# A change to a kernel

A Trainium2 kernel in raw Bass. Each change is traced through the code before it is run; then its result is given, and at the end why.

## The inputs

From the reference program:

~~~python
kernel_name = 'mk_decoder_postln_d1_seqx_r4_e0d5b6'
~~~

The reference program's inputs, by name, type and shape:

~~~text
x: float32 [2, 1024, 256]
ctx_1024: float32 [2, 77, 256]
mask_BxSxS2_ik1: int32 [2, 1024, 77]
L0_attn_Wq: float32 [256, 256]
L0_attn_Wk: float32 [256, 256]
L0_attn_Wv: float32 [256, 256]
L0_xattn_Wq: float32 [256, 256]
L0_xattn_bq: float32 [256]
L0_xattn_Wk: float32 [256, 256]
L0_xattn_bk: float32 [256]
L0_xattn_Wv: float32 [256, 256]
L0_xattn_bv: float32 [256]
L0_xattn_Wo: float32 [256, 256]
L0_xattn_bo: float32 [256]
L0_ffn_Wg: float32 [256, 8]
L0_ffn_bg: float32 [8]
L0_ffn_W1: float32 [8, 256, 512]
L0_ffn_b1: float32 [8, 512]
L0_ffn_W2: float32 [8, 512, 256]
L0_ffn_b2: float32 [8, 256]
L0_ffn_gamma: float32 [256]
L0_ffn_beta: float32 [256]
~~~

## The kernel

This version passes the check below. Parts that the changes do not touch are left out, as marked.

~~~python
from contextlib import ExitStack
import concourse.bass as bass
from concourse import mybir
ALU = mybir.AluOpType
ACT = mybir.ActivationFunctionType
AX_X = mybir.AxisListType.X
F32 = mybir.dt.float32
BF16 = mybir.dt.bfloat16
I32 = mybir.dt.int32
U32 = mybir.dt.uint32
P = 128
B, S, D = 2, 1024, 256
# ... lines 13 to 15 left out
NT = B * S // P
# ... lines 17 to 55 left out
HT = NT // 2
# ... lines 57 to 62 left out
def build(nc, t):
    with ExitStack() as ctx:
# ... lines 65 to 81 left out
        before = sb("before", [P, P])
# ... lines 83 to 104 left out
        spot = sb("spot", [P, HT, NE])
        spots = sb("spots", [P, 2, HT, NE])
# ... lines 107 to 109 left out
        fill = sb("fill", [P, NE, 8])
# ... lines 111 to 177 left out
        yg = sb("yg", [P, HT, 2, D])
# ... lines 179 to 196 left out
        chain, root_wanted, root_done = map(sem, ("chain", "root_wanted", "root_done"))
# ... lines 198 to 215 left out
        chosen_done, ranks_ready, row_done, tab_done = map(sem, ("chosen_done", "ranks_ready", "row_done", "tab_done"))
# ... lines 217 to 221 left out
        yg_loaded = [sem(f"yg_loaded{i}") for i in range(HT)]
# ... lines 223 to 232 left out
        RANKS = [bank[3][:, c:c + (HT + 1) * NE].rearrange("p (n e) -> p n e", e=NE) for c in (FREE, 128)]
# ... lines 234 to 243 left out
        def _(sp):
# ... lines 245 to 322 left out
            def load_block(m):
                h, i = m // HB, m % HB
                if i == 0:
                    sp.wait_ge(scattered[h], 16 * 2 * HT)
# ... lines 327 to 358 left out
        def _(pe):
# ... lines 360 to 452 left out
            def turn_x1(g):
# ... lines 454 to 457 left out
                elif g == 1:
                    pe.wait_ge(o_normed, UNITS + 1)
                elif g > 1:
# ... lines 461 to 471 left out
            def scores2(n, half):
# ... lines 473 to 475 left out
                if half == 0:
# ... lines 477 to 480 left out
                    elif n == 11:
                        pe.wait_ge(logits_taken, 1)
                    elif n == NT - 1:
# ... lines 484 to 539 left out
            def logits2(g):
# ... lines 541 to 543 left out
                elif g:
# ... lines 545 to 550 left out
            def rank(g):
# ... lines 552 to 557 left out
                for i in range(4):
                    n = 4 * (g % 2) + i
                    pe.matmul(RANKS[h][:, n, :], before16[:, :], chosen[:, 4 * g + i, :], start=(n == 0), stop=True, skip_group_check=True)
                    later = chosen[:, 4 * g + i:4 * g + i + 1, :].to_broadcast([P, HT - n, NE])
                    mm = pe.matmul(RANKS[h][:, n + 1:HT + 1, :], ones16[:, :], later, start=(n == 0), stop=True, skip_group_check=True)
# ... lines 563 to 574 left out
            def unit(it, k, last):
                u = it * 4 + k
                def ahead(i):
                    if i < STEPS:
                        scores(u, k, i)
                    elif not (last and k == 3):
# ... lines 581 to 597 left out
                for m in range(KT):
# ... lines 599 to 612 left out
                    if last and k == 3:
                        if m == 0:
                            turn_x1(0)
                        elif m == 1:
# ... lines 617 to 619 left out
                        elif m in START2:
# ... lines 621 to 700 left out
            for m in range(BLOCKS):
# ... lines 702 to 708 left out
                elif m == 3:
                    logits2(TG - 1)
                elif m == 5:
# ... lines 712 to 714 left out
        def _(dve):
# ... lines 716 to 788 left out
            def add_attention(tiles):
                marks = {}
                for n in list(tiles) + [None]:
# ... lines 792 to 841 left out
            def top_two(g):
                tiles = slice(4 * g, 4 * g + 4)
                dve.wait_ge(logits_ready, g + 1)
                dve.tensor_tensor(logits[:, tiles, :], LOGITS[g].rearrange("p (n e) -> p n e", e=NE),
# ... lines 846 to 853 left out
                link(dve.tensor_copy(topf[:, tiles, :], topi[:, tiles, :]))
                for j in range(2):
                    pk = dve.tensor_tensor(pick[:, j, tiles, :], iota[:, 0:NE].rearrange("p (o e) -> p o e", o=1).to_broadcast([P, 4, NE]),
                                           topf[:, tiles, j:j + 1].to_broadcast([P, 4, NE]), ALU.is_equal)
                link(pk)
                dve.tensor_tensor(chosen[:, tiles, :], pick[:, 0, tiles, :], pick[:, 1, tiles, :], ALU.add).then_inc(chosen_done, 1)
            def place(h):
                tiles = slice(HT * h, HT * h + HT)
                count, ends, starts = (blocks[:, i, :] for i in range(3))
                total = RANKS[h][:, HT, :]
                dve.wait_ge(ranks_ready, 2 * h + 2)
                link(dve.tensor_tensor(fill[:, :, :], total.rearrange("p (e o) -> p e o", o=1).to_broadcast([P, NE, 8]),
                                       efull[:, :].rearrange("p (o j) -> p o j", o=1).to_broadcast([P, NE, 8]), ALU.is_gt))
                link(dve.tensor_reduce(count, fill[:, :, :], AX_X, ALU.add))
                link(dve.tensor_tensor(fill[:, :, :], upto[:, :, :], count.rearrange("p (o e) -> p o e", o=1).to_broadcast([P, NE, NE]), ALU.mult))
                link(dve.tensor_reduce(ends, fill[:, :, :], AX_X, ALU.add))
                link(dve.tensor_tensor(starts, ends, count, ALU.subtract))
                link(dve.scalar_tensor_tensor(spot[:, :, :], starts.rearrange("p (o e) -> p o e", o=1).to_broadcast([P, HT, NE]), float(P),
                                              RANKS[h][:, 0:HT, :], ALU.mult, ALU.add))
                for j in range(2):
                    ml = dve.tensor_tensor(spots[:, j, :, :], pick[:, j, tiles, :], spot[:, :, :], ALU.mult)
                link(ml)
                link(dve.tensor_reduce(rowf[:, :, tiles], spots[:, :, :, :], AX_X, ALU.add))
                dve.tensor_copy(rowof[:, :, tiles], rowf[:, :, tiles]).then_inc(row_done, 1)
                link(dve.tensor_tensor(past[:, :, :], ends[:, 0:NE - 1].rearrange("p (o e) -> p o e", o=1).to_broadcast([P, HB, NE - 1]),
                                       iota[:, 0:HB].rearrange("p (i o) -> p i o", o=1).to_broadcast([P, HB, NE - 1]), ALU.is_le))
                link(dve.tensor_reduce(table[:, :], past[:, :, :], AX_X, ALU.add))
                dve.tensor_copy(tab[:, h, :], table[:, :]).then_inc(tab_done, 1)
                dve.tensor_tensor(gw[:, tiles, 0], top[:, tiles, 1], top[:, tiles, 0], ALU.subtract).then_inc(gap_done, 1)
            def weigh(h):
                tiles = slice(HT * h, HT * h + HT)
                dve.wait_ge(gap_exp, h + 1)
                link(dve.tensor_scalar(gw[:, tiles, 3], gw[:, tiles, 1], 1.0, None, ALU.add))
                link(dve.reciprocal(gw[:, tiles, 2], gw[:, tiles, 3]))
                link(dve.tensor_tensor(gw[:, tiles, 3], gw[:, tiles, 1], gw[:, tiles, 2], ALU.mult))
# ... lines 889 to 897 left out
                dve.wait_ge(hh_done, m + 1)
                dve.tensor_tensor(hl[:, m % 2, :, :], hid[:, m % 2, :, :], hh[:, m % 2, :, :], ALU.subtract).then_inc(hl_done, 1)
            def keep_y(m):
                h, i = m // HB, m % HB
                e = dve.value_load(tab[0:1, h, i:i + 1], min_val=0, max_val=NE - 1)
                dve.wait_ge(y_ready, m + 1)
                if m == 0:
                    dve.wait_ge(b2_loaded, 16)
                if m >= YB:
                    dve.wait_ge(ys_stored[m % YB], 16 * (m // YB))
                dve.tensor_tensor(ysb[:, m % YB, :], bank[Y_BANK[m % 2]][:, 0:D],
                                  b2[:, bass.ds(e, 1), :].rearrange("p o d -> p (o d)"), ALU.add).then_inc(y_done, 1)
            def mix(g):
                h = g // 2
                for n in range(4 * g, 4 * g + 4):
                    dve.wait_ge(yg_loaded[n % HT], 32 * h + 32)
                    ins = dve.scalar_tensor_tensor(acc[:, n, :], yg[:, n % HT, 0, :], gw[:, n, 2:3], xres[:, n, :], ALU.mult, ALU.add)
                link(ins)
                for n in range(4 * g, 4 * g + 4):
                    ins = dve.scalar_tensor_tensor(acc[:, n, :], yg[:, n % HT, 1, :], gw[:, n, 3:4], acc[:, n, :], ALU.mult, ALU.add)
                ins.then_inc(mixed, 1)
                dve.wait_ge(mixed, g + 1)
                group_stats(g)
            def normalise(u):
                sums = bank[7].rearrange("p (q j c) -> p q j c", q=4, c=VW)
                dve.wait_ge(o_turned, u + 2)
                dve.reciprocal(rden[:, :].rearrange("p (q j) -> p q j", q=4), sums[:, :, :, HD]).then_inc(o_recip, 1)
                dve.wait_ge(o_recip, u + 1)
                inv = rden[:, :].rearrange("p (q j o) -> p q j o", q=4, o=1).to_broadcast([P, 4, GH, HD])
                dst = attn[:, u // 4, u % 4, :, :].rearrange("p q (j d) -> p q j d", d=HD)
                dve.tensor_tensor(dst, sums[:, :, :, 0:HD], inv, ALU.mult).then_inc(o_normed, 1)
            def unit(it, k, last):
                u = it * 4 + k
                if last and k == 3:
                    normalise(u - 1)
                else:
                    for p in range(AHEAD, 16):
                        reduce_max(u + 1, k + 1, p)
                        if p == AHEAD + 2 and u:
                            normalise(u - 1)
                    negate(u + 1, k + 1)
                if last and k == 2:
                    keep_negrows(u + 1, k + 1)
                elif not (last and k == 3):
                    for p in range(AHEAD):
                        reduce_max(u + 2, k + 2, p)
                        if p == 0:
                            keep_negrows(u + 1, k + 1)
                if last and k == 3:
                    dve.wait_ge(mask_step, MASK_STEPS)
                    take(0)
                    take(1)
                    sum_probs(0)
                    take(2)
                    norm_x1(1)
                    sum_probs(1)
                if last and k == 2:
                    dve.wait_ge(loaded["late_loaded"], 16 * LATE)
                    dve.wait_ge(v_done, V_JOBS)
                    dve.wait_ge(o_normed, 2 * KT // 2 + 1)
                    link(add_attention(range(KT)))
                    moments(0, KT)
                    norm_x1(0)
            for it in range(3):
                for k in range(4):
                    unit(it, k, False)
            for k in range(4):
                unit(3, k, True)
            normalise(UNITS - 1)
            for n in range(NT):
                g, i = n // 4, n % 4
                for m in DIVIDED[i]:
                    if 1 < n + m < NT:
                        sum_probs(n + m)
                if n == 4:
                    root_moments(KT, NT)
                    norm_x1(2)
                if i == 0 and g:
                    bn = residual2(g - 1)
                if n + FAR < NT:
# ... lines 978 to 984 stand in the diff
                    if n == 3:
                        link(bn)
                        start_moments(KT, NT)
                if i == 3 and g == 1:
                    norm_x1(3)
                if n - 1 in NORM2:
                    j = NORM2.index(n - 1)
                    root_moments(4 * j, 4 * j + 4)
                    norm_x2(j)
                if n in NORM2:
                    j = NORM2.index(n)
                    link(bn)
                    start_moments(4 * j, 4 * j + 4)
                if i == 3 and g:
                    low_x2(g - 1)
            top_two(TG - 2)
            bn = residual2(TG - 1)
            link(bn)
            start_moments(NT - 4, NT)
            def group_stats(g):
                for n in range(4 * g, 4 * g + 4):
                    dve.bn_stats(stats[:, n, :], acc[:, n, :]).then_inc(stat_done, 1)
            def await_moments(k, g):
                if g < TG - 1:
                    dve.wait_ge(mom_done, MOMENTS.index((k, g)) + 1)
                else:
                    dve.wait_ge(stat_done, 4 * ORDER.index((k, g)) + 4)
                    moments(4 * g, 4 * g + 4)
            def first_norm(g):
                await_moments(0, g)
                dve.wait_ge(xb_done, g + 1)
                tiles = range(4 * g, 4 * g + 4)
                for n in tiles:
                    ins = dve.scalar_tensor_tensor(acc[:, n, :], acc[:, n, :], lnv[:, MEAN, n:n + 1], rows["gamma"][:, :], ALU.subtract, ALU.mult)
                link(ins)
                for n in tiles:
                    ins = dve.scalar_tensor_tensor(acc[:, n, :], acc[:, n, :], lnv[:, RSTD, n:n + 1], xres[:, n, :], ALU.mult, ALU.add)
                link(ins)
                group_stats(g)
            def last_norm(g):
                await_moments(1, g)
                for n in range(4 * g, 4 * g + 4):
                    dve.tensor_scalar(acc[:, n, :], acc[:, n, :], lnv[:, MEAN, n:n + 1], lnv[:, RSTD, n:n + 1],
                                      ALU.subtract, ALU.mult).then_inc(last_done, 1)
            for m in range(BLOCKS):
                split_hidden(m)
                if m:
                    keep_y(m - 1)
                if m == 0:
                    root_moments(NT - 4, NT)
                    norm_x2(TG - 1)
                    weigh(0)
                elif m == 3:
                    low_x2(TG - 1)
                elif m == 4:
                    top_two(TG - 1)
                elif m == 6:
                    place(1)
                elif m == 8:
                    weigh(1)
                for g in range(2):
                    if m == MIX[g]:
                        mix(g)
                    if m == FIRST[g]:
                        first_norm(g)
            keep_y(BLOCKS - 1)
            for g in (2, 3):
                mix(g)
            for g in (2, 3):
                first_norm(g)
            last_norm(TG - 1)
        @block.scalar
        def _(act):
            def high(n):
                act.wait_ge(qk_ready, n + 1)
                if n >= 3:
                    act.wait_ge(parts_stored[n % 3], 48 * (n // 3))
                act.activation(parts[:, n % 3, 0, :], bank[QK_BANK[n]], ACT.Copy).then_inc(hi_done, 1)
            def keep_values(m):
                act.wait_ge(v_ready, m + 1)
                g, pair = m // 2, m % 2
                for i in range(2):
                    tile = 4 * g + 2 * pair + i
                    b, kt = tile // KT, tile % KT
                    cp = act.activation(v_all[:, b * NG:(b + 1) * NG, kt, :, 0:HD],
                                        bank[V_BANK[m]][:, i * D:(i + 1) * D].rearrange("p (g j d) -> p g j d", g=NG, d=HD), ACT.Copy)
                cp.then_inc(v_done, 1)
            soon = [(w_in[n][:, :, :], t[n].rearrange("(c p) n -> p c n", p=P)) for n in ("cwk", "cwv")]
            soon += [(ctxT[:, :, :], t["ctxT"].rearrange("(c p) n -> p c n", p=P)),
                     (block8[:, :], t["block8"]), (iota[:, :], t["iota"]),
                     (cbq[:, :], t["cbq"].rearrange("(h p) -> p h", p=P)), (cbk[:, :], t["cbk"].rearrange("(h p) -> p h", p=P)),
                     (wg[:, :, :], t["wg"].rearrange("(c p) n -> p c n", p=P)),
                     (bg[:, :], t["bg"].rearrange("(o n) -> o n", o=1).to_broadcast([P, NE]))]
            soon += [(rows[n][:, :], t[n].rearrange("(o n) -> o n", o=1).to_broadcast([P, D])) for n in ("cbv", "cbo", "gamma", "beta")]
            assert len(soon) == SOON
            with nc.allow_non_contiguous_dma(reason="small bias vectors go over the partitions"):
# ... lines 1081 to 1149 left out
            def unit(it, k, last):
                u = it * 4 + k
                for i in range(2, STEPS):
                    exps(u, k, i)
                    if last and k == 3:
                        if i == 5:
                            keep_x1T(0)
                        elif i == 9:
                            keep_q2(0)
                        elif i == 4 * START2[1] + 5:
                            exp2(0)
                        elif i == 4 * START2[2] + 5:
# ... lines 1162 to 1202 left out
            def exp_gap(h):
                act.wait_ge(gap_done, h + 1)
                act.activation(gw[:, HT * h:HT * h + HT, 1], gw[:, HT * h:HT * h + HT, 0], ACT.Exp).then_inc(gap_exp, 1)
# ... lines 1206 to 1214 left out
            for m in range(BLOCKS):
# ... lines 1216 to 1220 left out
                elif m == 7:
# ... lines 1222 to 1226 left out
        @block.gpsimd
        def _(pool):
            pool.memset(v_all[:, :, :, :, HD:HD + 1], 1.0).then_inc(v_zeroed, 1)
            pool.wait_ge(v_zeroed, 1)
            pool.memset(v_all[:, :, :, :, HD + 1:VW], 0.0).then_inc(v_zeroed, 1)
            pool.wait_ge(v_zeroed, 2)
            for i in range(2):
                pool.memset(kstack[i][MAXROW:P, :, :], 1.0).then_inc(ones_set, 1)
                pool.wait_ge(ones_set, i + 1)
            pool.memset(zeros[:, :], 0.0).then_inc(zeros_set, 1)
            pool.memset(credit[:, 0:1], 0.0).then_inc(max_taken, 2)
            pool.wait_ge(max_taken, 2)
            pool.memset(credit[:, 1:2], 0.0).then_inc(probs_ready, 2)
            pool.wait_ge(probs_ready, 2)
            pool.memset(credit[:, 2:3], 0.0).then_inc(probs_used, PR)
            pool.wait_ge(probs_used, PR)
            pool.wait_ge(loaded["const_loaded"], 16)
            pool.tensor_copy(ident16[:, :], ident[:, :]).then_inc(ones_set, 1)
            for i, (s_, k_) in enumerate(((o_copied, 1), (o_turned, 1), (o_normed, 1))):
                pool.wait_ge(ones_set, 3 + i)
                pool.memset(credit[:, 3:4], 0.0).then_inc(s_, k_)
                pool.wait_ge(s_, k_)
                pool.memset(credit[:, 4:5], 0.0).then_inc(ones_set, 1)
            count = [0]
            def step(ins):
                ins.then_inc(mask_step, 1)
                count[0] += 1
                pool.wait_ge(mask_step, count[0])
            step(pool.memset(one[:, :], 1.0))
            step(pool.memset(power[:, :], -0.5))
            step(pool.memset(vbd[:, :, :, :, :], 0.0))
            pool.memset(ones16[:, :], 1.0).then_inc(constants_done, 1)
            pool.memset(credit[:, 5:6], 0.0).then_inc(v2_zeroed, 1)
            pool.wait_ge(loaded["late_loaded"], 16 * LATE)
            pool.tensor_copy(before16[:, :], before[:, :]).then_inc(constants_done, 1)
            step(pool.tensor_scalar(cap[:, :, :], maski[:, :, :], 0.0, -NO_CAP, ALU.is_equal, ALU.mult))
            step(pool.tensor_scalar(cap[:, :, :], cap[:, :, :], NO_CAP, MASKED, ALU.add, ALU.add))
            pool.wait_ge(k2_done, 1)
            for b in range(B):
                for half in range(2):
                    step(pool.tensor_tensor(kbd[:, b, half, :, :],
                                            k2T[:, half, b * SC:(b + 1) * SC].rearrange("p (o s) -> p o s", o=1).to_broadcast([P, 8, SC]),
                                            block8[:, :].rearrange("p (h o) -> p h o", o=1).to_broadcast([P, 8, SC]), ALU.mult))
            assert count[0] == MASK_STEPS
            def fill_sorted(h, i):
                lo, hi = i * HB // FILLS, (i + 1) * HB // FILLS
                pool.dma_start(xs[h].rearrange("(p r) c -> p r c", p=P)[:, lo:hi, :],
                               zeros[:, :].bitcast(BF16)[:, 0:2 * D].rearrange("p (o c) -> p o c", o=1).to_broadcast([P, hi - lo, 2 * D])).then_inc(filled[h], 16)
            WEIGHTS = ((w1raw, w1two, t["w1"].rearrange("e (c p) f -> e p c f", p=P), w1d),
                       (w2raw, w2two, t["w2"].rearrange("e (c p) f -> e p c f", p=P), w2d))
            def fetch_weights(e, k):
                raw, two, src, dst = WEIGHTS[k]
                pool.dma_start(raw[:, :].rearrange("p (c f) -> p c f", c=src.shape[2]), src[e]).then_inc(w_fetched[k], 16)
            def split_weights(e, k):
                raw, two, src, dst = WEIGHTS[k]
                m = 2 * e + k
                pool.wait_ge(w_fetched[k], 16 * e + 16)
                if e:
                    pool.wait_ge(w_stored[k], 16 * e)
                pool.tensor_copy(two[:, 0, :], raw[:, :]).then_inc(w_split, 1)
                pool.wait_ge(w_split, 2 * m + 1)
                pool.tensor_tensor(two[:, 1, :], raw[:, :], two[:, 0, :], ALU.subtract).then_inc(w_split, 1)
                pool.wait_ge(w_split, 2 * m + 2)
                pool.dma_start(dst[:, e, :], two[:, :, :].rearrange("p h n -> p (h n)")).then_inc(w_stored[k], 16)
            pool.wait_ge(v_done, V_JOBS)
            pool.wait_ge(qk_ready, QK_JOBS)
            pool.wait_ge(zeros_set, 1)
            for k in range(2):
                fetch_weights(0, k)
            for e in range(NE):
                fill_sorted(e // FILLS, e % FILLS)
                for k in range(2):
                    split_weights(e, k)
                    if e + 1 < NE:
                        fetch_weights(e + 1, k)
            for h in range(2):
                pool.wait_ge(filled[h], 16 * FILLS)
            def root(k, lo, hi):
                pool.wait_ge(root_wanted, k)
                pool.tensor_tensor(lnv[:, 5, lo:hi], lnv[:, 1, lo:hi], power[:, lo:hi], ALU.pow).then_inc(root_done, 1)
# ... lines 1307 to 1316 stand in the diff
            def over_heads(v):
                return v.rearrange("p (h o) -> p h o", o=1).to_broadcast([P, H, SC])
            def shift(n):
                pool.wait_ge(s2_max, n + 1)
                sc = sc2[:, n % SR, :, :]
                pool.tensor_tensor(sc, sc, over_heads(max2[:, n % SR, :]), ALU.subtract).then_inc(s2_shifted, 1)
            def divide(n):
                pool.wait_ge(s2_recip, n + 1)
                sc = sc2[:, n % SR, :, :]
                pool.tensor_tensor(sc, sc, over_heads(inv2[:, n % SR, :]), ALU.mult).then_inc(p2_done, 1)
            root(1, 0, KT)
            for n in range(4):
                add_bias2(n)
            shift(0)
            shift(1)
            divide(0)
            shift(2)
            divide(1)
            for n in range(NT):
                g, i = n // 4, n % 4
                for m in DIVIDED[i]:
                    if 1 < n + m < NT:
                        divide(n + m)
                if n + FAR < NT:
                    shift(n + FAR)
                if n == 3:
                    root(2, KT, NT)
                if n in NORM2:
                    j = NORM2.index(n)
# ... lines 1346 to 1353 stand in the diff
                for i in range(HT):
                    n = HT * h + i
                    if h and i % 4 == 0:
                        pool.wait_ge(mixed, i // 4 + 1)
                    for j in range(2):
                        pool.indirect_dma_start(yg[:, i, j, :], None, ys[h], bass.IndirectOffsetOnAxis(ap=rowof[:, j, n:n + 1], axis=0)).then_inc(yg_loaded[i], 16)
            def add_beta(g):
                pool.wait_ge(mixed, g + 1)
# ... lines 1362 to 1369 stand in the diff
                ins.then_inc(pool_chain, 1)
                links[0] += 1
                pool.wait_ge(pool_chain, links[0])
            def moments(k, g):
                lo, hi = 4 * g, 4 * g + 4
                mean, var, rstd, a, b, root_ = (lnv[:, i, lo:hi] for i in range(6))
                me, ve, mo, vo = (stats[:, lo:hi, i] for i in (1, 2, 4, 5))
                pool.wait_ge(stat_done, 4 * ORDER.index((k, g)) + 4)
                link(pool.tensor_tensor(mean, me, mo, ALU.add))
                link(pool.tensor_tensor(a, me, mo, ALU.subtract))
                link(pool.tensor_tensor(b, ve, vo, ALU.add))
                link(pool.tensor_scalar(mean, mean, 0.5, None, ALU.mult))
                link(pool.tensor_tensor(a, a, a, ALU.mult))
                link(pool.tensor_scalar(b, b, 1.0 / D, EPS, ALU.mult, ALU.add))
                link(pool.tensor_scalar(a, a, 0.25, None, ALU.mult))
                link(pool.tensor_tensor(var, a, b, ALU.add))
                link(pool.tensor_tensor(root_, var, power[:, lo:hi], ALU.pow))
                link(pool.tensor_tensor(a, root_, root_, ALU.mult))
                link(pool.tensor_tensor(a, a, var, ALU.mult))
                link(pool.tensor_scalar(a, a, -0.5, 1.5, ALU.mult, ALU.add))
                rs = pool.tensor_tensor(rstd, a, root_, ALU.mult)
                if k == 0:
                    rs.then_inc(mom_done, 1)
                else:
                    link(rs)
                    link(pool.tensor_tensor(a, mean, rstd, ALU.mult))
                    pool.tensor_scalar(lnv[:, 6, lo:hi], a, -1.0, None, ALU.mult).then_inc(mom_done, 1)
            for k, g in MOMENTS:
                if (k, g) == (0, 2):
                    gather(1)
                if (k, g) == (1, TG - 2):
                    root(7, NT - 4, NT)
                    add_beta(3)
                moments(k, g)
                if k == 0:
                    add_beta(g)
            root(8, NT - 4, NT)
def kernel(**inputs):
    import numpy as np
    import concourse.bacc as bacc
    from concourse.bass_utils import run_bass_kernel_spmd as run
    x = np.ascontiguousarray(inputs["x"]).reshape(B * S, D)
    def a(name):
        return np.ascontiguousarray(inputs[name])
    arrays = {
        "ctxT": np.ascontiguousarray(a("ctx_1024").reshape(B * SC, D).T), "mask": a("mask_BxSxS2_ik1").reshape(B * S, SC),
        "cwq": a("L0_xattn_Wq"), "cwk": a("L0_xattn_Wk"), "cwv": a("L0_xattn_Wv"), "cwo": a("L0_xattn_Wo"),
        "cbq": a("L0_xattn_bq"), "cbk": a("L0_xattn_bk"), "cbv": a("L0_xattn_bv"), "cbo": a("L0_xattn_bo"),
        "wg": a("L0_ffn_Wg"), "bg": a("L0_ffn_bg"), "w1": a("L0_ffn_W1"), "b1": a("L0_ffn_b1"),
        "w2": a("L0_ffn_W2"), "b2": a("L0_ffn_b2"), "gamma": a("L0_ffn_gamma"), "beta": a("L0_ffn_beta"),
        "x": x, "xT": np.ascontiguousarray(x.T),
        "wqT": np.ascontiguousarray(np.asarray(inputs["L0_attn_Wq"]).T),
        "wkT": np.ascontiguousarray(np.asarray(inputs["L0_attn_Wk"]).T),
        "wvT": np.ascontiguousarray(np.asarray(inputs["L0_attn_Wv"]).T),
        "ident": np.eye(P, dtype=np.float32),
        "block8": np.repeat(np.eye(8, dtype=np.float32), HD, axis=0),
        "iota": np.tile(np.arange(HB, dtype=np.float32), (P, 1)),
        "before": np.triu(np.ones((P, P), np.float32), 1),
    }
    nc = bacc.Bacc("TRN2", target_bir_lowering=False, num_devices=1)
    t = {n: nc.dram_tensor(f"in_{n}", a.shape, mybir.dt.from_np(a.dtype), kind="ExternalInput").ap() for n, a in arrays.items()}
    t["out"] = nc.dram_tensor("out_y", (B * S, D), F32, kind="ExternalOutput").ap()
    build(nc, t)
    r = run(nc, [{f"in_{n}": a for n, a in arrays.items()}], core_ids=[0])
    return r.results[0]["out_y"].reshape(B, S, D)
~~~

## The check

Each version is built for the chip and then run in the instruction-level simulator with its race detector on. The run must end, and the outputs must be finite and agree with the reference within bounds. A version can fail by a data race, a semaphore race, a deadlock, NaN or inf, wrong values, a read of memory that it has not written, or a refusal by the build. The simulator fills memory that was never written with NaN and refuses most reads of bytes that still belong to an earlier tile.

## Change 1, to the kernel above

~~~diff
--- before.py
+++ after.py
@@ -978,7 +978,7 @@
                     take(n + FAR)
                 if n + FAR in (10, 14):
                     top_two((n + FAR - 10) // 4)
-                if n == NT - 3:
+                if n == NT - 4:
                     place(0)
                 if n < 4:
                     bn = add_attention(range(KT + 2 * n, KT + 2 * n + 2))
@@ -1307,10 +1307,10 @@
             def add_bias2(n):
                 pool.wait_ge(x1_done, n // 4 * 4 + 4)
                 pool.tensor_tensor(xres[:, n, :], x1[:, n % 4, :], rows["cbo"][:, :], ALU.add).then_inc(x1b_done, 1)
-            def scatter(g):
-                h = g // 2
+            def scatter(tiles):
+                h = tiles[0] // HT
                 pool.wait_ge(row_done, h + 1)
-                for n in range(4 * g, 4 * g + 4):
+                for n in tiles:
                     pool.wait_ge(xlow_done, n + 1)
                     for j in range(2):
                         pool.indirect_dma_start(xs[h], bass.IndirectOffsetOnAxis(ap=rowof[:, j, n:n + 1], axis=0), xrow[:, n, :], None).then_inc(scattered[h], 16)
@@ -1346,8 +1346,10 @@
                     root(3 + j, 4 * j, 4 * j + 4)
                 if n + 4 < NT:
                     add_bias2(n + 4)
-                if n in (NT - 2, NT - 1):
-                    scatter(n - (NT - 2))
+                if n == NT - 4:
+                    scatter(range(0, 2))
+                elif n == NT - 3:
+                    scatter(range(2, HT))
             def gather(h):
                 for i in range(YB):
                     pool.wait_ge(ys_stored[i], 16 * len(range(i, (h + 1) * HB, YB)))
@@ -1362,8 +1364,7 @@
                 pool.tensor_tensor(xres[:, 4 * g:4 * g + 4, :], xres[:, 4 * g:4 * g + 4, :],
                                    rows["beta"][:, :].rearrange("p (o d) -> p o d", o=1).to_broadcast([P, 4, D]), ALU.add).then_inc(xb_done, 1)
             root(6, NT - 4, NT)
-            for g in (2, 3):
-                scatter(g)
+            scatter(range(HT, NT))
             gather(0)
             links = [0]
             def link(ins):
~~~

### Trace

1. The diff, hunk by hunk.
- DVE loop: `place(0)` moves from `n == NT - 3` to `n == NT - 4`. With NT = 2·1024/128 = 16 that is 13 to 12. It touches RANKS[0] in bank 3, fill, blocks, spot, spots, rowf, rowof, past, table, tab and gw, and semaphores ranks_ready, chain, row_done, tab_done and gap_done.
- Pool `scatter`: takes a range of tiles, with `h = tiles[0] // HT`. It touches row_done, xlow_done, rowof, xrow, xs and scattered.
- Pool loop: scatters at n = 14 and 15 become n = 12 (tiles 0, 1) and n = 13 (tiles 2 to 7).
- Pool tail: groups 2 and 3 become `scatter(range(HT, NT))`.

2. Counts of the scatter. HT = 8. The first two calls cover 2 + 6 = 8 tiles, two DMAs each, 16 per DMA: 256 on scattered[0]. The reader's `sp.wait_ge(scattered[h], 16 * 2 * HT)` asks for 256. The tail has tiles[0] = 8, so h = 1, and 16 DMAs give 256 again. Indices run 0, 1, then 2 to 7, then 8 to 15; none is lost or repeated. Closed by that wait.

3. Does an early scatter read unready rows? `pool.wait_ge(row_done, h + 1)` is met by the rowof copy of `place(0)`. `pool.wait_ge(xlow_done, n + 1)` asks at most 8 for the first half. `low_x2(g - 1)` runs at n = 7 and n = 11 for groups 0 and 1, so all eight tiles precede DVE step 12. The zero fill of xs is covered by `pool.wait_ge(filled[h], 16 * FILLS)`, far earlier. The new scatter reads nothing unguarded.

4. Can Pool and DVE block each other at n = 12? Pool first divides, shifts and possibly runs `root`, then waits for row_done. DVE at n = 12 runs its `sum_probs` over the same DIVIDED entries as Pool, then `residual2(2)`, `take(15)` and `place(0)`. Pool's divides for that step lie ahead of its scatter. `place(0)` itself waits only for `ranks_ready` 2, from PE. `top_two(1)` has raised chosen_done: the pre-loop takes 0, 1, 2 make FAR = 3 the natural value, so n + FAR = 14 falls at n = 11. The place of `rank(1)` in the PE stream is left out, so this direction cannot be fully closed, but no printed line forms a cycle.

5. Neighbours of the moved call on DVE. At n = 12, i = 0 and g = 3, so `bn = residual2(g - 1)` is issued first; its returned instruction is kept and not linked yet. Later in the same body come `place(0)`, and only after it
`if n in NORM2: ... link(bn)` and `start_moments(4 * j, 4 * j + 4)`.
The question is whether the links inside `place(0)` may stand between an instruction and its late link.

6. What a link does. DVE's definition is left out. Pool's is printed: `ins.then_inc(pool_chain, 1)`, `links[0] += 1`, `pool.wait_ge(pool_chain, links[0])`. DVE has the semaphore `chain` and uses `link` in the same way, after each producer and before its reader. In that form the increment goes on the instruction where it already stands in the queue, while the count and the wait belong to where `link` is called. A link called late on `bn` therefore puts an early increment into the stream and counts it late.

7. Where does the late link fall for j = 2? `start_moments(8, 12)` needs `residual2(2)` for tiles 8 to 11, which is issued at n = 12, and `norm_x2(2)` must precede `low_x2(2)` at n = 15. So NORM2[2] is at least 12. In the version that passes, `place(0)` stood at n = 13 ahead of the NORM2 block of that trip. Had NORM2[2] been 13 or 14, the links of `place(0)` would already have stood between `bn` and `link(bn)`. With a link as in step 6, only NORM2[2] = 12 keeps the old order sound: `link(bn)` at the end of trip 12, then `place(0)` in trip 13. The value itself is in an omitted line; this is deduced from the old version passing.

8. Trip 12 by hand after the change. Let chain's counted total be c before it.
- `residual2(2)` ends with bn; its +1, attached later, will make chain c + 1 when bn completes.
- `place(0)`: the first link is on the `fill` compare and waits for chain ≥ c + 1. That is already met by bn, before the compare's own increment.
- `tensor_reduce(count, fill, ...)` may then start while the compare is still writing `fill`.
- Its link waits for c + 2, which the compare's increment meets, not the reduce's. The multiply by `upto` then reads `count` and overwrites `fill` beside the reduce.
- The same shift by one continues through `ends`, `starts`, `spot`, `spots`, `rowf`, `past` and `table`.
- `link(bn)` afterwards waits for the full total and restores the count, so nothing hangs on it.

9. Does queue order on DVE rescue these reads? No. The Trainium skill's VectorE page states that the drain between operations does not make a same-engine read after write safe, and that a semaphore is needed; it measured stale `tensor_reduce` results. An intervening DVE operation removed the staleness there, but the compare and the reduce are adjacent. Every wait meant to order them is one increment short, so the accesses to `fill` are unordered.

10. Remaining places. `pick` is read after the `link(pk)` of `top_two(1)` one trip earlier, and `top` is covered by links before that. RANKS[0] is guarded by `ranks_ready`; some other users of bank 3 are in omitted lines. `exp_gap(0)` still waits for gap_done 1. In the tail, `residual2(TG - 1)` is followed at once by `link(bn)`, so the late pairing arises only in the loop. No operand shape or dtype is new.

11. Weighing. The scatter split is sound in counts and guards. The move of `place(0)` sits between `bn` and its deferred link, and makes each wait of the place chain one short. The first access to suffer is the reduce over `fill`, before any wrong row index could spread through the scatter. The remaining doubt is the unseen DVE `link` and NORM2, and the unseen PE place of `rank(1)` for a deadlock. The forecast is a data race on `fill` in `place(0)`.

Verdict before the run: it fails with a data race (chance of passing: 27 in 100).

### Result

The version failed with a data race.

~~~text
RaceCondition: Single-core race (core 0)
READ(fill) without proper synchronization with prior op WRITE(fill) which is DVE instruction #602, but this READ is only synchronized with DVE instructions through #600.
Prior Instruction I-13119 : DVE TensorTensor wait:S[ranks_ready]>=2 out=[dt.float32@fill_set:[[64, 128], [1, 64]]] in=[dt.float32@quad_set+1920:[[2048, 128], [1, 8], [0, 8]], dt.float32@efull_set:[[8, 128], [0, 8], [1, 8]]] op=AluOpType.is_gt  update:S[chain]++1
Current Instruction I-13121 : DVE TensorReduce wait:S[chain]>=65 out=[dt.float32@blocks_set:[[24, 128], [1, 8]]] in=[dt.float32@fill_set:[[64, 128], [8, 8], [1, 8]]] op=AluOpType.add axis=AxisListType.X  update:S[chain]++1
~~~

## Trying a fix

Step 8 found this fault: the reduce waits for `chain` >= 65, which `bn`'s late-attached increment already helps to meet. Its READ of `fill` is therefore covered only through DVE #600, while the compare that writes `fill` is #602. `place(0)` must follow `link(bn)`.

~~~diff
--- before.py
+++ after.py
@@ -979,6 +979,4 @@
                 if n + FAR in (10, 14):
                     top_two((n + FAR - 10) // 4)
-                if n == NT - 4:
-                    place(0)
                 if n < 4:
                     bn = add_attention(range(KT + 2 * n, KT + 2 * n + 2))
@@ -996,4 +994,6 @@
                     link(bn)
                     start_moments(4 * j, 4 * j + 4)
+                if n == NT - 4:
+                    place(0)
                 if i == 3 and g:
                     low_x2(g - 1)
~~~

With NORM2[2] deduced as 12, `link(bn)` now counts its increment before `place(0)` adds any, so each wait in the place chain covers its own producer. Trip 12 keeps both the early placement and the early scatters. Pool's `root` precedes its scatter, matching `start_moments` before `place(0)`. The remaining risks are the omitted `start_moments`, the unseen place of `rank(1)` in the PE stream, and a fault hidden behind this race; a pass is likely. Chance of passing: 86 in 100.

The patched version passed the check.

The run confirms that the order `link(bn)`, `start_moments`, `place(0)` passes; the patched version was not run on a chip. The patch cures the fault: each wait in `place(0)` again needs its own producer. The early placement in trip 12 and the split scatters stay. Only the place ahead of `link(bn)` and `start_moments` is given up. The value 12 for NORM2[2] and the behaviour of DVE's `link` rest on left-out lines. No other printed place needs the same repair.

## Why change 1 failed

A wait for a count orders a reader after its producer only if the count cannot be reached without that producer. A late `link` adds its increment early in the queue and counts it late, so a link called in between waits for one increment too few, and is unsafe where it must order a reader after its own producer. Before the change, `place(0)` ran a trip later, after `link(bn)`.

A chip would be exposed too: the Trainium skill's VectorE page says the drain does not make a same-engine read after write safe.

The trace in hindsight. Steps 5 to 9 decided it and hold: the first pair in the message is the compare and the reduce over `fill`, as forecast.

Steps 6 and 7 rested on the left-out DVE `link` and `NORM2`. The result supports both: the patched version, with `place(0)` below the NORM2 block of trip 12, passes. Step 4 left the place of `rank(1)` open; the patched version keeps `place(0)` at n = 12 and the new scatters, so in the simulator no deadlock arises. The pairs that step 8 lists after the first are not in the message, so they are only likely.

To carry over. When a block that calls a counting `link` is moved, look for an instruction issued earlier whose own `link` is called later: its early increment makes every wait in between one short.
